# A change to a kernel

A Trainium2 kernel in Tile for eight cores. Each change is traced through the code before it is run; then its result is given, and at the end why.

## The inputs

From the reference program:

~~~python
kernel_name = 'mk_adaln_d1_jaxref_r8_ad3f20'
_drawn_inputs = setup_float32
def setup_float32(seed: int=0):
    np.random.seed(seed)
    _w = jnp.asarray
    def _L0_attn_setup():
        import jax, jax.numpy as jnp
        import numpy as np
        NUM_HEADS = 16
        LN_EPS = 1e-05
        key = jax.random.key(0)
        ks = jax.random.split(key, 5)
        B, S, E = (4, 128, 128)
        x = jax.random.normal(ks[0], (B, S, E), dtype=jnp.float32)
        Wq = jax.random.normal(ks[1], (E, E), dtype=jnp.float32) * E ** (-0.5)
        Wk = jax.random.normal(ks[2], (E, E), dtype=jnp.float32) * E ** (-0.5)
        Wv = jax.random.normal(ks[3], (E, E), dtype=jnp.float32) * E ** (-0.5)
        Wo = jax.random.normal(ks[4], (E, E), dtype=jnp.float32) * E ** (-0.5)
        gamma = jnp.ones((E,), dtype=jnp.float32)
        beta = jnp.zeros((E,), dtype=jnp.float32)
        return {'x': x, 'Wq': Wq, 'Wk': Wk, 'Wv': Wv, 'Wo': Wo, 'gamma': gamma, 'beta': beta}
    _L0_attn_in = _L0_attn_setup()
    def _L0_ffn_setup():
        import jax, jax.numpy as jnp
        import numpy as np
        E, K = (8, 2)
        key = jax.random.key(0)
        ks = jax.random.split(key, 5)
        B, S, H, I = (2, 128, 128, 512)
        scale_h = 1.0 / np.sqrt(H)
        scale_i = 1.0 / np.sqrt(I)
        return {'hidden_states': jax.random.normal(ks[0], (B, S, H), jnp.float32), 'conf_w': jax.random.normal(ks[1], (E, H), jnp.float32) * 0.1 * scale_h, 'conf_b': jnp.zeros((E,), jnp.float32), 'gate_w': jax.random.normal(ks[2], (E, I, H), jnp.float32) * scale_h, 'up_w': jax.random.normal(ks[3], (E, I, H), jnp.float32) * scale_h, 'down_w': jax.random.normal(ks[4], (E, H, I), jnp.float32) * scale_i, 'wealth': jnp.ones((E,), jnp.float32)}
    _L0_ffn_in = _L0_ffn_setup()
    _L0_c = _w((lambda *s: np.random.randn(*s).astype(np.float32) * 0.05)(8, 128))
    _L0_wmod = _w((lambda *s: np.random.randn(*s).astype(np.float32) * 0.05)(128, 6 * 128) * 128 ** (-0.5))
    _d = {'L0_attn_x': _L0_attn_in['x'], 'L0_attn_Wq': _L0_attn_in['Wq'], 'L0_attn_Wk': _L0_attn_in['Wk'], 'L0_attn_Wv': _L0_attn_in['Wv'], 'L0_attn_Wo': _L0_attn_in['Wo'], 'L0_attn_gamma': _L0_attn_in['gamma'], 'L0_attn_beta': _L0_attn_in['beta'], 'L0_ffn_conf_w': _L0_ffn_in['conf_w'], 'L0_ffn_conf_b': _L0_ffn_in['conf_b'], 'L0_ffn_gate_w': _L0_ffn_in['gate_w'], 'L0_ffn_up_w': _L0_ffn_in['up_w'], 'L0_ffn_down_w': _L0_ffn_in['down_w'], 'L0_ffn_wealth': _L0_ffn_in['wealth'], 'L0_c': _L0_c, 'L0_wmod': _L0_wmod}
    _x0 = _d['L0_attn_x']
    _d['L0_attn_x'] = jax.random.normal(jax.random.fold_in(jax.random.key(0), 1), (8, 512, 128), dtype=_x0.dtype)
    del _x0
    return _d
def setup_float32(seed=0):
    import zlib
    import numpy as np
    out = dict(_drawn_inputs(seed))
    spreads = {'L0_attn_gamma': (1.0, 0.2),
     'L0_attn_beta': (0.0, 0.33),
     'L0_ffn_conf_b': (0.0, 0.1),
     'L0_ffn_wealth': (1.0, 0.2)}
    factors = {}
    for name, (base, spread) in spreads.items():
        noise = np.random.default_rng([zlib.crc32(name.encode()), seed]).standard_normal(out[name].shape)
        drawn = base * np.exp(spread * noise) if base else spread * noise
        out[name] = jnp.asarray(drawn.astype(out[name].dtype))
    for name, factor in factors.items():
        out[name] = (out[name] * factor).astype(out[name].dtype)
    return out
def setup_inputs():
    return {k: jnp.asarray(v).astype(jnp.bfloat16) for k, v in setup_float32(0).items()}
~~~

## The kernel

This version passes the check below.

~~~python
import concourse.bass as bass
import concourse.tile as tile
from concourse import mybir
F32 = mybir.dt.float32
BF = mybir.dt.bfloat16
AF = mybir.ActivationFunctionType
OP = mybir.AluOpType
AX = mybir.AxisListType
CORES = ("core_a", "core_b", "hbm")
GROUP = [list(range(8))]
EPS = 1e-5
SCALE = 8 ** -0.5
LOW = -3.0e38
def input_shard_spec():
    return {
        "L0_attn_x": (CORES, None, None),
        "L0_c": (CORES, None),
        "L0_ffn_gate_w": (CORES, None, None),
        "L0_ffn_up_w": (CORES, None, None),
        "L0_ffn_down_w": (CORES, None, None),
    }
def kernel(tc, ins, outs):
    nc = tc.nc
    V, S, T, G = nc.vector, nc.scalar, nc.tensor, nc.gpsimd
    out = outs[0]
    x_d = ins["L0_attn_x"]
    with tc.sbuf_pool(name="cst", bufs=1) as cst, tc.sbuf_pool(name="wk", bufs=3) as wk, \
            tc.psum_pool(name="sc", bufs=2) as scp, tc.psum_pool(name="one", bufs=1) as onep:
        def t(shape, dt, name):
            return cst.tile(shape, dt, name=name)
        def load(shape, name, src, eng=nc.sync):
            tl = t(shape, BF, name)
            eng.dma_start(out=tl[:], in_=src)
            return tl
        x_b = t([128, 4, 128], BF, "x_b")
        xv = x_d[0].rearrange("(t p) e -> p t e", p=128)
        wmod = t([128, 768], BF, "wmod")
        nc.sync.dma_start(out=x_b[:, 0], in_=xv[:, 0])
        c_col = load([128, 1], "c_col", ins["L0_c"][:, :].rearrange("o p -> p o"), nc.scalar)
        S.preload_act_table_set("exp_and_others")
        nc.sync.dma_start(out=wmod[:, 0:256], in_=ins["L0_wmod"][:, 0:256])
        nc.sync.dma_start(out=x_b[:, 1:4], in_=xv[:, 1:4])
        raw = {n: load([128, 128], "raw" + n, ins["L0_attn_" + n][:, :]) for n in ("Wq", "Wk", "Wv")}
        nc.sync.dma_start(out=wmod[:, 256:768], in_=ins["L0_wmod"][:, 256:768])
        raw["Wo"] = load([128, 128], "rawWo", ins["L0_attn_Wo"][:, :])
        gam = load([128, 1], "gam", ins["L0_attn_gamma"][:].unsqueeze(1))
        bet = load([128, 1], "bet", ins["L0_attn_beta"][:].unsqueeze(1))
        cw = load([8, 128], "cw", ins["L0_ffn_conf_w"][:, :])
        gw = load([128, 4, 128], "gw", ins["L0_ffn_gate_w"][0].rearrange("(p c) h -> p c h", c=4))
        uw = load([128, 4, 128], "uw", ins["L0_ffn_up_w"][0].rearrange("(p c) h -> p c h", c=4))
        dw = load([128, 128, 4], "dw", ins["L0_ffn_down_w"][0].rearrange("h (p c) -> h p c", c=4))
        cb_row = load([1, 8], "cb_row", ins["L0_ffn_conf_b"][:].unsqueeze(0))
        wl = load([128, 8], "wl", ins["L0_ffn_wealth"][:].unsqueeze(0).broadcast_to([128, 8]))
        hT = t([128, 512], BF, "hT")
        WT = {n: t([128, 128], BF, n + "T") for n in ("Wq", "Wk", "Wv", "Wo", "Wg", "Wc")}
        QT = t([128, 4, 512], BF, "QT")
        KT = t([128, 512], BF, "KT")
        mine = t([128, 1536], BF, "mine")
        every = t([128, 8, 1536], BF, "every")
        bw = t([128, 128], F32, "bw")
        xb = t([128, 4, 128], F32, "xb")
        x1 = t([128, 4, 128], F32, "x1")
        h2T = t([128, 512], BF, "h2T")
        hcT = t([128, 8, 512], BF, "hcT")
        cmb = t([128, 4, 8], BF, "cmb")
        cwT = t([128, 8], BF, "cwT")
        wlh = t([128, 8], F32, "wlh")
        gbb = t([128, 128], F32, "gbb")
        mod = t([128, 6], F32, "mod")
        ca1 = t([128, 1], F32, "ca1")
        cb1 = t([128, 1], F32, "cb1")
        ga = t([128, 1], F32, "ga")
        sb = t([128, 1], F32, "sb")
        sil = t([128, 1], BF, "sil")
        sg = t([128, 1], F32, "sg")
        ident = t([128, 128], BF, "ident")
        mhalf = t([128, 4], F32, "mhalf")
        m16 = t([128, 16], F32, "m16")
        hm = t([128, 4], F32, "hm")
        Vp = t([128, 4, 16, 9], BF, "Vp")
        ones1 = t([1, 128], BF, "ones1")
        top = t([128, 8], F32, "top")
        cent = t([128, 128], BF, "cent")
        rs1 = t([128, 4], F32, "rs1")
        mv1 = t([128, 4, 2], F32, "mv1")
        st1 = t([128, 4, 6], F32, "st1")
        obank = onep.tile([128, 2, 256], F32, name="O")
        def rstd(rs, var, n):
            G.tensor_scalar(out=rs, in0=var, scalar1=EPS, scalar2=None, op0=OP.add)
            G.tensor_tensor(out=rs, in0=rs, in1=mhalf[:, 0:n], op=OP.pow)
        z1 = t([128, 4, 128], BF, "z1")
        def norm1(eng, b):
            eng.tensor_scalar(out=z1[:, b], in0=x_b[:, b], scalar1=mv1[:, b, 0:1], scalar2=rs1[:, b:b + 1],
                              op0=OP.subtract, op1=OP.mult)
        def select(tile_, op, fill, base, pattern, cm):
            G.affine_select(out=tile_, in_=tile_, compare_op=op, fill=fill, base=base, pattern=pattern, channel_multiplier=cm)
        def clampgate(dst, src, n, nm):
            m = t([128, n], F32, "cg" + nm)
            s = t([128, n], F32, "cs" + nm)
            V.tensor_scalar(out=m[:], in0=src, scalar1=-1.0, scalar2=0.5, op0=OP.mult, op1=OP.max)
            V.tensor_scalar(out=s[:], in0=src, scalar1=0.0, scalar2=0.5, op0=OP.is_ge, op1=OP.subtract)
            V.tensor_tensor(out=m[:], in0=src, in1=m[:], op=OP.max)
            V.tensor_tensor(out=dst, in0=m[:], in1=s[:], op=OP.mult)
        def tok(b):
            return slice(b * 128, (b + 1) * 128)
        def qkv(b, tr, banks):
            sl = tok(b)
            zps = onep.tile([128, 128], BF, name=tr)
            T.transpose(out=zps[:], in_=z1[:, b], identity=ident[:])
            V.tensor_scalar(out=hT[:, sl], in0=zps[:], scalar1=ca1[:], scalar2=mod[:, 0:1], op0=OP.mult, op1=OP.add)
            yield
            if len(banks) == 3:
                kp, qp, vp = (onep.tile([128, 128], F32, name=n)[:] for n in banks)
            else:
                ps = onep.tile([128, 3, 128], F32, name=banks[0])
                kp, qp, vp = (ps[:, i] for i in range(3))
            T.matmul(out=qp, lhsT=WT["Wq"][:], rhs=hT[:, sl], start=True, stop=True)
            T.matmul(out=kp, lhsT=WT["Wk"][:], rhs=hT[:, sl], start=True, stop=True)
            T.matmul(out=vp, lhsT=hT[:, sl], rhs=WT["Wv"][:], start=True, stop=True)
            V.tensor_tensor(out=QT[:, :, sl], in0=qp.unsqueeze(1).broadcast_to([128, 4, 128]),
                            in1=hm[:].unsqueeze(2).broadcast_to([128, 4, 128]), op=OP.mult)
            (S.copy if b == 0 else V.tensor_copy)(out=KT[:, sl], in_=kp)
            yield
            V.tensor_copy(out=Vp[:, b, :, 0:8], in_=vp.rearrange("p (d h) -> p h d", h=16))
        def soft(qb):
            O = obank[:, qb % 2, 0:144].rearrange("p (h d) -> p h d", d=9)
            rec = wk.tile([128, 16], F32, name="rec")
            V.reciprocal(out=rec[:], in_=O[:, :, 8])
            a = wk.tile([128, 16, 8], BF, name="a", bufs=4)
            V.tensor_tensor(out=a[:], in0=O[:, :, 0:8], in1=rec[:].unsqueeze(2).broadcast_to([128, 16, 8]), op=OP.mult)
            return a
        def chain(qb, a):
            sl = tok(qb)
            ms = "m1" if qb == 1 else "m0"
            af = a[:].rearrange("p h d -> p (h d)")
            zp2 = onep.tile([128, 128], BF, name=ms)
            T.transpose(out=zp2[:], in_=af, identity=ident[:])
            st2 = wk.tile([128, 6], F32, name="st2")
            V.bn_stats(out=st2[:], in_=af)
            mv2 = wk.tile([128, 2], F32, name="mv2")
            V.bn_aggr(out=mv2[:], in_=st2[:])
            rs2 = wk.tile([128, 1], F32, name="rs2")
            rstd(rs2[:], mv2[:, 1:2], 1)
            lnT = wk.tile([128, 128], BF, name="lnT")
            V.tensor_copy(out=lnT[:], in_=zp2[:])
            yield
            ops = onep.tile([128, 128], F32, name=ms)
            T.matmul(out=ops[:], lhsT=lnT[:], rhs=WT["Wc"][:], start=True, stop=True)
            V.scalar_tensor_tensor(out=x1[:, qb], in0=ops[:], scalar=rs2[:], in1=xb[:, qb], op0=OP.mult, op1=OP.add)
            st3 = wk.tile([128, 6], F32, name="st3")
            V.bn_stats(out=st3[:], in_=x1[:, qb])
            mv3 = wk.tile([128, 2], F32, name="mv3")
            V.bn_aggr(out=mv3[:], in_=st3[:])
            rs3 = wk.tile([128, 1], F32, name="rs3")
            rstd(rs3[:], mv3[:, 1:2], 1)
            yield
            z3 = wk.tile([128, 128], BF, name="z3")
            V.tensor_scalar(out=z3[:], in0=x1[:, qb], scalar1=mv3[:, 0:1], scalar2=rs3[:], op0=OP.subtract, op1=OP.mult)
            yield
            zp3 = onep.tile([128, 128], BF, name=ms)
            T.transpose(out=zp3[:], in_=z3[:], identity=ident[:])
            V.tensor_scalar(out=h2T[:, sl], in0=zp3[:], scalar1=cb1[:], scalar2=sb[:], op0=OP.mult, op1=OP.add)
            yield
            lps = onep.tile([128, 8], F32, name=ms)
            T.matmul(out=lps[:], lhsT=h2T[:, sl], rhs=cwT[:], start=True, stop=False)
            T.matmul(out=lps[:], lhsT=ones1[:], rhs=cb_row[:], start=False, stop=True)
            yield
            th = wk.tile([128, 8], F32, name="th")
            S.activation(out=th[:], in_=lps[:], func=AF.Tanh, scale=0.5)
            bid = wk.tile([128, 8], F32, name="bid")
            V.scalar_tensor_tensor(out=bid[:], in0=th[:], scalar=1.0, in1=wlh[:], op0=OP.add, op1=OP.mult)
            m8 = wk.tile([128, 8], F32, name="m8")
            V.max(out=m8[:], in_=bid[:])
            mid = wk.tile([128, 1], F32, name="mid")
            V.tensor_scalar(out=mid[:], in0=m8[:, 0:1], scalar1=m8[:, 1:2], scalar2=-0.5, op0=OP.add, op1=OP.mult)
            V.tensor_copy(out=top[:, 0:2], in_=m8[:, 0:2])
            rep = wk.tile([128, 8], F32, name="rep")
            V.match_replace(out=rep[:], in_to_replace=top[:], in_values=bid[:], imm_value=LOW)
            yield
            tw = wk.tile([128, 8], F32, name="tw")
            S.activation(out=tw[:], in_=bid[:], func=AF.Tanh, bias=mid[:])
            V.tensor_scalar(out=rep[:], in0=rep[:], scalar1=LOW / 2, scalar2=0.5, op0=OP.is_le, op1=OP.mult)
            V.scalar_tensor_tensor(out=cmb[:, qb], in0=tw[:], scalar=1.0, in1=rep[:], op0=OP.add, op1=OP.mult)
            yield
            for q in range(2):
                bps = onep.tile([128, 4, 128], F32, name=ms)
                for e in range(4):
                    T.matmul(out=bps[:, e], lhsT=cmb[:, qb, 4 * q + e:4 * q + e + 1].broadcast_to([128, 128]), rhs=ident[:],
                             start=True, stop=True)
                V.tensor_tensor(out=hcT[:, 4 * q:4 * q + 4, sl], in0=bps[:], in1=h2T[:, sl].unsqueeze(1).broadcast_to([128, 4, 128]),
                                op=OP.mult)
                yield
        def expert_weights():
            for i, src in enumerate((lambda c: gw[:, c, :], lambda c: uw[:, c, :], lambda c: dw[:, :, c])):
                ps = onep.tile([128, 512], BF, name="w")
                for c in range(4):
                    T.transpose(out=ps[:, c * 128:(c + 1) * 128], in_=src(c), identity=ident[:])
                V.tensor_copy(out=mine[:, i * 512:(i + 1) * 512], in_=ps[:])
                yield
            with tc.collective(replica_groups=GROUP, shared_outs=[every[:]], sems=1) as cc:
                (recv,) = cc.sems
                cc.remote_dma_broadcast_einops(every[:], mine[:], remote_sem=recv, repeat="R p f -> S p R f")
                cc.wait_inc(recv, 16, acquire=[every[:]])
        def out_weights():
            mps = onep.tile([128, 4], F32, name="m1")
            for k in range(4):
                T.matmul(out=mps[:, k:k + 1], lhsT=wmod[:, (k + 2) * 128:(k + 3) * 128], rhs=sil[:], start=True, stop=True)
            V.tensor_copy(out=mod[:, 2:6], in_=mps[:])
            V.tensor_scalar(out=cb1[:], in0=mod[:, 4:5], scalar1=0.5, scalar2=1.0, op0=OP.mult, op1=OP.add)
            V.tensor_scalar(out=sb[:], in0=mod[:, 3:4], scalar1=0.5, scalar2=None, op0=OP.mult)
            clampgate(ga[:], mod[:, 2:3], 1, "a")
            V.tensor_scalar(out=raw["Wo"][:], in0=raw["Wo"][:], scalar1=ga[:], scalar2=None, op0=OP.mult)
            yield
            ps = onep.tile([128, 2, 128], BF, name="m1")
            T.transpose(out=ps[:, 0], in_=raw["Wo"][:], identity=ident[:])
            T.transpose(out=ps[:, 1, 0:8], in_=cw[:], identity=ident[0:8, 0:8])
            V.tensor_copy(out=WT["Wo"][:], in_=ps[:, 0])
            V.tensor_copy(out=cwT[:], in_=ps[:, 1, 0:8])
            V.tensor_scalar(out=WT["Wg"][:], in0=WT["Wo"][:], scalar1=gam[:], scalar2=None, op0=OP.mult)
            yield
            ps = onep.tile([128, 3, 128], F32, name="m1")
            T.matmul(out=ps[:, 0], lhsT=cent[:], rhs=WT["Wg"][:], start=True, stop=True)
            T.matmul(out=ps[:, 1], lhsT=bet[:].broadcast_to([128, 128]), rhs=WT["Wo"][:], start=True, stop=True)
            T.matmul(out=ps[:, 2], lhsT=sil[:].broadcast_to([128, 128]), rhs=wmod[:, 640:768], start=True, stop=True)
            V.tensor_copy(out=WT["Wc"][:], in_=ps[:, 0])
            V.tensor_copy(out=bw[:], in_=ps[:, 1])
            G.tensor_tensor(out=xb[:], in0=x_b[:], in1=bw[:].unsqueeze(1).broadcast_to([128, 4, 128]), op=OP.add)
            V.tensor_copy(out=gbb[:], in_=ps[:, 2])
            V.tensor_scalar(out=wlh[:], in0=wl[:], scalar1=0.5, scalar2=None, op0=OP.mult)
        queue = []
        def tick():
            for gen in queue[:]:
                if next(gen, "end") == "end":
                    queue.remove(gen)
        def finish(gen):
            for _ in gen:
                pass
        orders = ([0], [0, 1], [0, 1, 2], [0, 1, 3, 2])
        units = [(qb, kb, hh) for qb in range(4) for kb in orders[qb] for hh in range(2)]
        scores, probs, souts = {}, {}, {}
        def score(k):
            if k >= len(units):
                return
            qb, kb, hh = units[k]
            sp = scores[k] = scp.tile([128, 2, 4, 128], F32, name="sc")
            for jj in range(2):
                rows = slice(64 * hh + 32 * jj, 64 * hh + 32 * jj + 32)
                T.matmul(out=sp[:, jj], lhsT=KT[rows, tok(kb)], rhs=QT[rows, :, tok(qb)], start=True, stop=True)
        def expo(k):
            qb, kb, hh = units[k]
            P = probs[k] = wk.tile([128, 8, 128], BF, name="P", bufs=5)
            S.activation(out=P[:], in_=scores[k][:].rearrange("p a b q -> p (a b) q"), func=AF.Exp)
            if kb == qb:
                select(P[:], OP.is_ge, 0.0, 0, [[0, 8], [1, 128]], -1)
        def pv(k, half):
            if k < 0 or k >= len(units):
                return
            qb, kb, hh = units[k]
            O = obank[:, qb % 2, 0:144].rearrange("p (h d) -> p h d", d=9)
            first = k == 0 or units[k - 1][0] != qb
            last = (k + 1 == len(units) or units[k + 1][0] != qb)
            for i in range(4 * half, 4 * half + 4):
                h = 8 * hh + i
                T.matmul(out=O[:, h], lhsT=probs[k][:, i], rhs=Vp[:, kb, h], start=(first and i == 0), stop=last,
                         skip_group_check=True)
            if last and half == 1:
                souts[qb] = soft(qb)
                queue.append(chain(qb, souts[qb]))
        hids, ffns, ys = {}, {}, {}
        def gateup(k):
            if k >= 32:
                return
            g, e = divmod(k, 8)
            if k % 3 == 0:
                gt, ut = (onep.tile([128, 4, 128], F32, name=n)[:] for n in ("w", "m1"))
            else:
                gu = scp.tile([128, 2, 4, 128], F32, name="sc")
                gt, ut = gu[:, 0], gu[:, 1]
            ffns[k] = (gt, ut)
            for c in range(4):
                T.matmul(out=gt[:, c], lhsT=every[:, e, c * 128:(c + 1) * 128], rhs=h2T[:, tok(g)], start=True, stop=True)
            for c in range(4):
                T.matmul(out=ut[:, c], lhsT=every[:, e, 512 + c * 128:512 + (c + 1) * 128], rhs=hcT[:, e, tok(g)],
                         start=True, stop=True)
        def hidden(k):
            if k >= 32:
                return
            gt, ut = ffns[k]
            sg_ = wk.tile([128, 4, 128], BF, name="sg_")
            S.activation(out=sg_[:], in_=gt, func=AF.Silu)
            hid = hids[k] = wk.tile([128, 4, 128], BF, name="hid")
            V.tensor_tensor(out=hid[:], in0=ut, in1=sg_[:], op=OP.mult)
        def down(k):
            if k < 0:
                return
            g, e = divmod(k, 8)
            if e == 0:
                ys[g] = obank[:, 0, 0:128] if g % 2 == 0 else onep.tile([128, 128], F32, name="m0")[:]
            y = ys[g]
            for c in range(4):
                T.matmul(out=y, lhsT=hids[k][:, c], rhs=every[:, e, 1024 + c * 128:1024 + (c + 1) * 128],
                         start=(e == 0 and c == 0), stop=(e == 7 and c == 3), skip_group_check=True)
            if e == 7:
                yg = wk.tile([128, 128], F32, name="yg")
                V.tensor_tensor(out=yg[:], in0=y, in1=gbb[:], op=OP.mult)
                res = wk.tile([128, 128], BF, name="res")
                V.tensor_tensor(out=res[:], in0=yg[:], in1=x1[:, g], op=OP.add)
                allr = t([128, 8, 128], BF, "allr%d" % g)
                with tc.collective(replica_groups=GROUP, shared_outs=[allr[:]], sems=1) as cc:
                    (recv2,) = cc.sems
                    cc.remote_dma_broadcast_einops(allr[:], res[:], remote_sem=recv2, repeat="R p f -> S p R f")
                    cc.wait_inc(recv2, 16, acquire=[allr[:]])
                nc.sync.dma_start(out=out[:, tok(g), :].rearrange("r p e -> p r e"), in_=allr[:])
        E = mybir.EngineType
        with tc.manual_schedule(engines={E.PE, E.Activation, E.DVE, E.Pool}):
            zer = t([128, 512], BF, "zer")
            V.memset(zer[:], 0.0)
            warm = onep.tile([128, 512], F32, name="m0")
            for _ in range(7):
                T.matmul(out=warm[:], lhsT=zer[:, 0:128], rhs=zer[:], start=True, stop=True)
            V.memset(ident[:], 0.0)
            V.memset(m16[:], SCALE)
            V.memset(mhalf[:], -0.5)
            select(ident[:], OP.not_equal, 1.0, 0, [[-1, 128]], 1)
            select(m16[:], OP.is_ge, 0.0, 0, [[-8, 16]], 1)
            select(m16[:], OP.is_ge, 0.0, 7, [[8, 16]], -1)
            G.memset(ones1[:], 1.0)
            G.memset(top[:], LOW)
            G.memset(cent[:], -1.0 / 128)
            select(cent[:], OP.not_equal, 127.0 / 128, 0, [[-1, 128]], 1)
            V.memset(Vp[:], 1.0)
            V.tensor_reduce(out=hm[:], in_=m16[:].rearrange("p (j r) -> p r j", r=4), axis=AX.X, op=OP.add)
            S.activation(out=sg[:], in_=c_col[:], func=AF.Tanh, scale=0.5)
            def bn(b):
                V.bn_stats(out=st1[:, b], in_=x_b[:, b])
            def aggr(b):
                V.bn_aggr(out=mv1[:, b], in_=st1[:, b])
            bn(0)
            aggr(0)
            rstd(rs1[:, 0:1], mv1[:, 0:1, 1], 1)
            V.scalar_tensor_tensor(out=sil[:], in0=sg[:], scalar=1.0, in1=c_col[:], op0=OP.add, op1=OP.mult)
            mps = onep.tile([128, 2], F32, name="m0")
            for k in range(2):
                T.matmul(out=mps[:, k:k + 1], lhsT=wmod[:, k * 128:(k + 1) * 128], rhs=sil[:], start=True, stop=True)
            V.tensor_scalar(out=ca1[:], in0=mps[:, 1:2], scalar1=0.5, scalar2=1.0, op0=OP.mult, op1=OP.add)
            V.tensor_scalar(out=mod[:, 0:1], in0=mps[:, 0:1], scalar1=0.5, scalar2=None, op0=OP.mult)
            bn(1)
            norm1(V, 0)
            aggr(1)
            rstd(rs1[:, 1:2], mv1[:, 1:2, 1], 1)
            wpa = scp.tile([128, 2, 1024], BF, name="sc")
            wpb = scp.tile([128, 2, 1024], BF, name="sc")
            first = qkv(0, "w", ("m0", "m1", "w"))
            for i, n in enumerate(("Wq", "Wk")):
                T.transpose(out=wpa[:, i, 0:128], in_=raw[n][:], identity=ident[:])
                S.copy(out=WT[n][:], in_=wpa[:, i, 0:128])
            next(first)
            T.transpose(out=wpb[:, 0, 0:128], in_=raw["Wv"][:], identity=ident[:])
            S.copy(out=WT["Wv"][:], in_=wpb[:, 0, 0:128])
            bn(2)
            bn(3)
            next(first)
            score(0)
            norm1(V, 1)
            finish(first)
            aggr(2)
            aggr(3)
            rstd(rs1[:, 2:4], mv1[:, 2:4, 1], 2)
            second = qkv(1, "m0", ("m1",))
            next(second)
            score(1)
            expo(0)
            finish(second)
            norm1(V, 2)
            norm1(V, 3)
            score(2)
            expo(1)
            queue += [out_weights(), qkv(2, "w", ("w",))]
            tick()
            for k in range(2, len(units)):
                n = len(units) - 1
                if k + 1 < len(units):
                    score(k + 1)
                else:
                    gateup(0)
                expo(k)
                pv(k - 2, 0)
                pv(k - 2, 1)
                tick()
                if k == 3:
                    queue.append(qkv(3, "w", ("w",)))
                if k == 5:
                    queue.append(expert_weights())
            pv(n - 1, 0)
            pv(n - 1, 1)
            hidden(0)
            gateup(1)
            pv(n, 0)
            pv(n, 1)
            hidden(1)
            tick()
            clampgate(gbb[:], gbb[:], 128, "b")
            gateup(2)
            for k in range(0, 32):
                hidden(k + 2)
                down(k)
                gateup(k + 3)
                tick()
~~~

## The check

Each version is built for the chip and then run in the instruction-level simulator with its race detector on. The run must end, and the outputs must be finite and agree with the reference within bounds. A version can fail by a data race, a semaphore race, a deadlock, NaN or inf, wrong values, a read of memory that it has not written, or a refusal by the build. The simulator fills memory that was never written with NaN and refuses most reads of bytes that still belong to an earlier tile. Tile gives a tile its slot at its first write; tiles of one tag take their slots in the order in which the code first writes them, while other ready work may be reordered; a deadlock over slots is found when the kernel is built.

## Change 1, to the kernel above

~~~diff
--- before.py
+++ after.py
@@ -95,12 +95,15 @@
         def select(tile_, op, fill, base, pattern, cm):
             G.affine_select(out=tile_, in_=tile_, compare_op=op, fill=fill, base=base, pattern=pattern, channel_multiplier=cm)
         def clampgate(dst, src, n, nm):
-            m = t([128, n], F32, "cg" + nm)
-            s = t([128, n], F32, "cs" + nm)
-            V.tensor_scalar(out=m[:], in0=src, scalar1=-1.0, scalar2=0.5, op0=OP.mult, op1=OP.max)
-            V.tensor_scalar(out=s[:], in0=src, scalar1=0.0, scalar2=0.5, op0=OP.is_ge, op1=OP.subtract)
-            V.tensor_tensor(out=m[:], in0=src, in1=m[:], op=OP.max)
-            V.tensor_tensor(out=dst, in0=m[:], in1=s[:], op=OP.mult)
+            hi = t([128, n], F32, "ch" + nm)
+            lo = t([128, n], F32, "cl" + nm)
+            pos = t([128, n], F32, "cp" + nm)
+            G.tensor_scalar(out=hi[:], in0=src, scalar1=0.5, scalar2=0.25, op0=OP.mult, op1=OP.max)
+            G.tensor_scalar(out=lo[:], in0=src, scalar1=0.5, scalar2=-0.25, op0=OP.mult, op1=OP.min)
+            G.tensor_scalar(out=pos[:], in0=src, scalar1=0.0, scalar2=None, op0=OP.is_ge)
+            G.tensor_tensor(out=hi[:], in0=hi[:], in1=lo[:], op=OP.subtract)
+            G.tensor_tensor(out=hi[:], in0=hi[:], in1=pos[:], op=OP.mult)
+            G.tensor_tensor(out=dst, in0=hi[:], in1=lo[:], op=OP.add)
         def tok(b):
             return slice(b * 128, (b + 1) * 128)
         def qkv(b, tr, banks):
@@ -131,7 +134,7 @@
             return a
         def chain(qb, a):
             sl = tok(qb)
-            ms = "m1" if qb == 1 else "m0"
+            ms = "m1" if qb % 2 else "m0"
             af = a[:].rearrange("p h d -> p (h d)")
             zp2 = onep.tile([128, 128], BF, name=ms)
             T.transpose(out=zp2[:], in_=af, identity=ident[:])
@@ -146,6 +149,7 @@
             yield
             ops = onep.tile([128, 128], F32, name=ms)
             T.matmul(out=ops[:], lhsT=lnT[:], rhs=WT["Wc"][:], start=True, stop=True)
+            yield
             V.scalar_tensor_tensor(out=x1[:, qb], in0=ops[:], scalar=rs2[:], in1=xb[:, qb], op0=OP.mult, op1=OP.add)
             st3 = wk.tile([128, 6], F32, name="st3")
             V.bn_stats(out=st3[:], in_=x1[:, qb])
@@ -153,6 +157,7 @@
             V.bn_aggr(out=mv3[:], in_=st3[:])
             rs3 = wk.tile([128, 1], F32, name="rs3")
             rstd(rs3[:], mv3[:, 1:2], 1)
+            yield
             yield
             z3 = wk.tile([128, 128], BF, name="z3")
             V.tensor_scalar(out=z3[:], in0=x1[:, qb], scalar1=mv3[:, 0:1], scalar2=rs3[:], op0=OP.subtract, op1=OP.mult)
@@ -206,10 +211,12 @@
             for k in range(4):
                 T.matmul(out=mps[:, k:k + 1], lhsT=wmod[:, (k + 2) * 128:(k + 3) * 128], rhs=sil[:], start=True, stop=True)
             V.tensor_copy(out=mod[:, 2:6], in_=mps[:])
-            V.tensor_scalar(out=cb1[:], in0=mod[:, 4:5], scalar1=0.5, scalar2=1.0, op0=OP.mult, op1=OP.add)
-            V.tensor_scalar(out=sb[:], in0=mod[:, 3:4], scalar1=0.5, scalar2=None, op0=OP.mult)
             clampgate(ga[:], mod[:, 2:3], 1, "a")
-            V.tensor_scalar(out=raw["Wo"][:], in0=raw["Wo"][:], scalar1=ga[:], scalar2=None, op0=OP.mult)
+            G.tensor_scalar(out=raw["Wo"][:], in0=raw["Wo"][:], scalar1=ga[:], scalar2=None, op0=OP.mult)
+            G.tensor_scalar(out=cb1[:], in0=mod[:, 4:5], scalar1=0.5, scalar2=1.0, op0=OP.mult, op1=OP.add)
+            G.tensor_scalar(out=sb[:], in0=mod[:, 3:4], scalar1=0.5, scalar2=None, op0=OP.mult)
+            G.tensor_scalar(out=wlh[:], in0=wl[:], scalar1=0.5, scalar2=None, op0=OP.mult)
+            yield
             yield
             ps = onep.tile([128, 2, 128], BF, name="m1")
             T.transpose(out=ps[:, 0], in_=raw["Wo"][:], identity=ident[:])
@@ -224,9 +231,11 @@
             T.matmul(out=ps[:, 2], lhsT=sil[:].broadcast_to([128, 128]), rhs=wmod[:, 640:768], start=True, stop=True)
             V.tensor_copy(out=WT["Wc"][:], in_=ps[:, 0])
             V.tensor_copy(out=bw[:], in_=ps[:, 1])
-            G.tensor_tensor(out=xb[:], in0=x_b[:], in1=bw[:].unsqueeze(1).broadcast_to([128, 4, 128]), op=OP.add)
             V.tensor_copy(out=gbb[:], in_=ps[:, 2])
-            V.tensor_scalar(out=wlh[:], in0=wl[:], scalar1=0.5, scalar2=None, op0=OP.mult)
+            for b in range(4):
+                G.tensor_tensor(out=xb[:, b], in0=x_b[:, b], in1=bw[:], op=OP.add)
+                yield
+            clampgate(gbb[:], gbb[:], 128, "b")
         queue = []
         def tick():
             for gen in queue[:]:
@@ -271,8 +280,8 @@
             if k >= 32:
                 return
             g, e = divmod(k, 8)
-            if k % 3 == 0:
-                gt, ut = (onep.tile([128, 4, 128], F32, name=n)[:] for n in ("w", "m1"))
+            if k >= 6 and k % 3 == 0:
+                gt, ut = (onep.tile([128, 4, 128], F32, name=n)[:] for n in ("w", "m0"))
             else:
                 gu = scp.tile([128, 2, 4, 128], F32, name="sc")
                 gt, ut = gu[:, 0], gu[:, 1]
@@ -295,7 +304,7 @@
                 return
             g, e = divmod(k, 8)
             if e == 0:
-                ys[g] = obank[:, 0, 0:128] if g % 2 == 0 else onep.tile([128, 128], F32, name="m0")[:]
+                ys[g] = onep.tile([128, 128], F32, name="m1")[:] if g == 2 else obank[:, g % 2, 0:128]
             y = ys[g]
             for c in range(4):
                 T.matmul(out=y, lhsT=hids[k][:, c], rhs=every[:, e, 1024 + c * 128:1024 + (c + 1) * 128],
@@ -372,10 +381,12 @@
             expo(0)
             finish(second)
             norm1(V, 2)
+            score(2)
+            queue += [out_weights()]
+            tick()
+            expo(1)
             norm1(V, 3)
-            score(2)
-            expo(1)
-            queue += [out_weights(), qkv(2, "w", ("w",))]
+            queue += [qkv(2, "w", ("w",))]
             tick()
             for k in range(2, len(units)):
                 n = len(units) - 1
@@ -387,7 +398,7 @@
                 pv(k - 2, 0)
                 pv(k - 2, 1)
                 tick()
-                if k == 3:
+                if k == 2:
                     queue.append(qkv(3, "w", ("w",)))
                 if k == 5:
                     queue.append(expert_weights())
@@ -399,7 +410,6 @@
             pv(n, 1)
             hidden(1)
             tick()
-            clampgate(gbb[:], gbb[:], 128, "b")
             gateup(2)
             for k in range(0, 32):
                 hidden(k + 2)
~~~

### Trace

1. Hunks in order.
- `clampgate`: four Vector ops become six Pool ops; new `cst` tiles `ch*`, `cl*`, `cp*`.
- `chain`: tag `ms` is `m1` for qb 1 and 3, `m0` for 0 and 2. New yields stand after the `ops` matmul and after `rstd(rs3...)`.
- `out_weights`: gate, Wo scaling, `cb1`, `sb`, `wlh` on Pool; an extra yield; `xb` written one block per step; the `gbb` clamp moved in.
- `gateup`: units 0..5 use `sc`; from 6 on every third uses `w` and `m0`.
- `down`: y in `obank[:, g % 2, 0:128]` for g 0, 1, 3 and in `m1` for g = 2.
- Driver: one tick for `out_weights` alone, `norm1(V, 3)` later, `qkv(3)` queued at k = 2, late `gbb` clamp removed.

2. Clamp arithmetic. The old value is max(|x|, 0.5) times +0.5 or -0.5. The new one has hi = max(0.5x, 0.25), lo = min(0.5x, -0.25), and the result (hi - lo)*pos + lo, which is hi for x >= 0 and lo otherwise. At x = 0 both give 0.25; at x = -2 both give -1. Does `dst` being `src` for `gbb` hurt? All three reads of `src` precede the last write `out=dst`. The results agree up to fp32 rounding.

3. Are the Pool operands legal? `mod`, `ga`, `raw["Wo"]`, `wl`, `xb`, `x_b`, `bw`, `gbb` are all `cst` tiles in SBUF. PSUM is still read by Vector: `V.tensor_copy(out=mod[:, 2:6], in_=mps[:])` and the copies of `ps`. The Trainium skill's GPSIMD page warns that consecutive Pool instructions do not order different Q7 cores. Each of these ops works partition by partition, so a core reads its own partitions, and Tile tracks the tiles. The names `cha`, `cla`, `cpa`, `chb`, `clb`, `cpb` collide with nothing. Growth is about one 512-byte row plus small tiles.

4. Generator segments, needed for slots. The four named engines follow code order.
- `chain`: C1 zp2 written and read; C2 `ops` written (held); C3 `ops` read, rs3; C4 empty; C5 z3; C6 zp3; C7 `lps` written (held); C8 `lps` read; C9 cmb; C10 and C11 bps; C12 end.
- `out_weights`: O1 mps; O2 empty; O3 transposes; O4 Wc, bw, gbb copies and xb[0]; O5..O7 xb[1..3]; O8 clamp.
- `qkv`: K1; K2 (held); K3.

A held one-slot tile that Vector reads would deadlock if another generator writes that tag and reads it on Vector before the holder's read is issued. The schedule must be counted.

5. Early ticks. `finish(second)` reads its `m1` tile before O1 takes `m1`. Tick: O1. Next tick: O2, K1(2).
- k=2: O3, K2(2), then qkv(3) is queued.
- k=3: `pv(1)` queues chain 0. O4, K3(2), K1(3), C1(0). Does K1(3) take `w` while qkv(2) holds it? K3(2) issues the Vp copy earlier in this same tick, since qkv(2) stands before qkv(3).
- k=4: O5, K2(3), C2(0). `WT["Wc"]` was copied in O4.
- k=5: O6, K3(3), C3(0), which reads xb[0] from O4. Expert weights are queued.
- k=6: O7, C4(0), E1. `w` was released by K3(3).

`norm1(V, 3)` precedes the loop, so `z1[:, 3]` is there for K1(3). Score(6) at k=5 needs block 2 from K2(2), and score(12) at k=11 needs block 3 from K2(3); both are earlier.

6. Middle ticks.
- k=7: O8, C5(0), E2, C1(1) on `m1`, free since O4's copies.
- k=8: C6(0), E3, C2(1). k=9: C7(0), E4, C3(1). k=10: C8(0), C4(1).
- k=11: C9(0), C5(1). k=12: C10(0), C6(1).
- k=13: C11(0), C7(1), C1(2). Chains 0 and 2 share `m0`; C11(0) issues its Vector read of bps before C1(2) writes zp2.
- k=14: C12(0), C8(1), C2(2). k=15: C9(1), C3(2). k=16: C10(1), C4(2). k=17: C11(1), C5(2). k=18: end of chain 1, C6(2). k=19: C7(2).

Held `m0` and `m1` tiles thus never meet another writer of their tag. C3(1) reads xb[1], written in O5. C6(0) reads `cb1` and `sb` from O1, and C8(0) reads `wlh` from O1.

7. Is `gateup(0)` at k=19 early? Chain 0 wrote its last hcT at k=13, and the `every` wait was issued at k=9. It takes score(18)'s `sc` slot, whose reader expo(18) is already issued. Gateup(1) takes score(19)'s slot, after expo(19). Gateup(2) follows hidden(0).

8. Tail. After the loop `pv(19)` queues chain 3; the tick does C8(2), which reads `lps` in `m0`, and C1(3) on `m1`, free since k=17.
- k=0: gateup(3) after hidden(1); C9(2), C2(3).
- k=1: gateup(4) after hidden(2); C10(2), C3(3).
- k=2: gateup(5) after hidden(3); C11(2), the last `m0` use of chain 2; C4(3).
- k=3: gateup(6) takes `w` and `m0`. This was the suspected cycle: had chain 2 still needed `m0`, its Vector read would stand before hidden(6) and wait on it. `V.tensor_tensor(out=hcT[...], in0=bps[:]...)` of C11(2) was issued one iteration earlier, and the tick now ends chain 2 and runs C5(3).
- k=4: hidden(6), gateup(7) in gateup(4)'s slot after hidden(4); C6(3).
- k=5: hidden(7), gateup(8) after hidden(5); C7(3). k=6: hidden(8), gateup(9) on `w`/`m0` after hidden(6); C8(3).
- C11(3) falls at k=9, the end at k=10.

Later triples repeat this; gateup(30) at k=27 follows hidden(27).

9. Data for later groups: gateup(8) at k=5 needs chain 1, done in the main loop. Gateup(16) at k=13 needs chain 2, done at k=2. Gateup(24) at k=21 needs chain 3, done at k=9.

10. The y tiles. Down(16) takes `m1`, last read by C11(3) at k=9; nothing else asks for `m1` afterwards. For g=1, `obank[:, 1, 0:128]` was last read by `soft(3)`, issued before down(0), and Tile serializes engines on one bank. Does `start=True` break an open group? The PSUM page says a first matmul clears the bits of the whole bank, not the data. Down(7) ends group 0 before down(8) starts group 1, and all `pv` groups have ended. The Vector read of y[0] is ordered with down(8) by the same-bank tracking. G=3 in half 1 starts after g=2, which is in another bank.

11. `gbb` is clamped in O8 at k=7, once; its first reader is down(7). No second clamp remains. `wk` tags: at most two chains overlap, with three buffers, and `a` has four.

12. Weighing: no fault was followed to an end. PSUM keeps the same eight banks. The riskiest new access is gateup(6) writing `m0`, closed by the bps read of chain 2 at q = 1, issued in iteration k=2. What the printed lines cannot settle is whether the builder accepts each Pool ALU op; nothing shown refuses one. The forecast is a pass.

Verdict before the run: it passes the check (chance of passing: 86 in 100).

### Result

The version passed the check.

## Why change 1 passed

A near version deadlocked:

~~~text
concourse.bass_interp.DeadlockException: Deadlock detected!
Tile m0_874 (needed by I-875, InstMatmult from kernel.py::193) is waiting for a slot of tag 'm0' (without tag= or offset=, a tile's tag is its name) of pool 'one' (bufs=1); all of that tag's slots are held by m0_855.
If the tiles on a line above must be live at the same time, raise bufs= for their tag or give some of them another tag.
Core 0, ins I-876, InstMatmult from kernel.py::193 deadlocked waiting for instruction I-875, InstMatmult from kernel.py::193 to start in instruction I-876
[cut]
~~~

From that version to this one:

~~~diff
--- before.py
+++ after.py
@@ -135,5 +135,5 @@
         def chain(qb, a):
             sl = tok(qb)
-            ms = "m1" if qb == 1 else "m0"
+            ms = "m1" if qb % 2 else "m0"
             af = a[:].rearrange("p h d -> p (h d)")
             zp2 = onep.tile([128, 128], BF, name=ms)
@@ -281,6 +281,6 @@
                 return
             g, e = divmod(k, 8)
-            if k % 3 == 0:
-                gt, ut = (onep.tile([128, 4, 128], F32, name=n)[:] for n in ("w", "m1"))
+            if k >= 6 and k % 3 == 0:
+                gt, ut = (onep.tile([128, 4, 128], F32, name=n)[:] for n in ("w", "m0"))
             else:
                 gu = scp.tile([128, 2, 4, 128], F32, name="sc")
@@ -305,5 +305,5 @@
             g, e = divmod(k, 8)
             if e == 0:
-                ys[g] = obank[:, 0, 0:128] if g % 2 == 0 else onep.tile([128, 128], F32, name="m0")[:]
+                ys[g] = onep.tile([128, 128], F32, name="m1")[:] if g == 2 else obank[:, g % 2, 0:128]
             y = ys[g]
             for c in range(4):
~~~

The change splits the `ops` matmul from its Vector read by a new `yield`, so an `ops` tile now stays held over a step. The risky place is where chains 2 and 3 overlap.

In iteration k=0 the tick runs chain 2's `cmb` step, then chain 3's `ops` matmul. In k=1 chain 2 comes first: it writes `bps`, and its Vector product of `bps` stands before chain 3's read of `ops`.

With `ms = "m1" if qb == 1 else "m0"` both tiles share the one slot of `m0`. `bps` waits for the read of `ops`, that read stands behind the product, and the product waits for `bps`.

The message shows this: I-875 needs `m0_874`, and `m0_855` holds the slot. The message does not name the holder's line, but the last `m0` tile that the code writes before this `bps` is chain 3's `ops`, and counting tiles and instructions from it through `hidden(3)`, `down(1)` and `gateup(4)` to `bps` gives 19, the gap from 855 to 874.

`ms = "m1" if qb % 2 else "m0"` puts chain 3 on `m1`, which, with `gateup` moved off it by the second hunk, is unused since chain 1's last `bps` read at k=17. The kernel before the change had the old tag line, but read `ops` in the step that wrote it. The deciding rule, one slot per tag with `bufs=1`, comes from the code and the message.

On a chip. No chip run of this version is shown, and a pass in the simulator leaves that open.

The trace in hindsight. The forecast was right. Steps 6 and 8 decided it: their tick lists put chain 3 on `m1` while chain 2 finishes on `m0`. The trace did not say that `ops` of chain 3, held from k=0 to k=1, would block chain 2's `bps` on a shared tag; it ranked `gateup(6)` on `m0` as the riskiest access.

Step 11 is false: "at most two chains overlap". At k=13 three do: chain 0 at C11, chain 1 at C7, chain 2 at C1, and chain 0 is still queued until k=14. Three buffers still suffice. Step 7 speaks of the `every` wait as issued at k=9; `cc.wait_inc` executes nothing there, and it is the later reads of `every` that wait for the count.

The pass settles for the build the open doubt in step 12 about Pool ALU ops. No step rested on left-out lines.

To carry over. When a yield is added between a PSUM tile's write and its read in interleaved generators, list tick by tick which generators hold each one-slot tag, including the last overlap after the main loop.
